# A change to a kernel

A Trainium2 kernel in raw Bass. Each change is traced through the code before it is run; then its result is given, and at the end why.

## The inputs

From the reference program:

~~~python
kernel_name = 'mk_rec_standalone_d1_rec_r8_c9d8d2'
_drawn_inputs = setup_inputs
def setup_inputs(seed: int=0):
    np.random.seed(seed)
    _w = jnp.asarray
    def _rec_inputs():
        import jax
        import jax.numpy as jnp
        _rk = jax.random.key(seed)
        r_x = -0.0002422 + 0.999987 * jax.random.normal(jax.random.fold_in(_rk, 1), (2048, 50, 32), jnp.float32)
        return r_x
    r_x = _rec_inputs()
    def _L0_rec_setup():
        import jax, jax.numpy as jnp
        import numpy as np
        B, N, D, T, HOPS = (2048, 50, 32, 2, 1)
        key = jax.random.key(seed)
        ks = jax.random.split(key, 12)
        s = 0.05
        return {'x': jax.random.normal(ks[0], (B, N, D), jnp.float32), 'masker_param': jax.random.normal(ks[1], (T, N * D, N * N), jnp.float32) * s, 'masker_bias': jax.random.normal(ks[2], (T, N * N), jnp.float32) * s, 'weight': jax.random.normal(ks[3], (HOPS, D, D), jnp.float32) * s, 'w_ih': jax.random.normal(ks[4], (3 * D, D), jnp.float32) * s, 'w_hh': jax.random.normal(ks[5], (3 * D, D), jnp.float32) * s, 'b_ih': jax.random.normal(ks[6], (3 * D,), jnp.float32) * s, 'b_hh': jax.random.normal(ks[7], (3 * D,), jnp.float32) * s, 'bn_gamma': jnp.ones((T * N * D,), jnp.float32), 'bn_beta': jnp.zeros((T * N * D,), jnp.float32), 'ln_gamma': jnp.ones((T, N, D), jnp.float32), 'ln_beta': jnp.zeros((T, N, D), jnp.float32), 'attn_w': jax.random.normal(ks[8], (1, D), jnp.float32) * s, 'attn_b': jax.random.normal(ks[9], (1,), jnp.float32) * s}
    _L0_rec_all = _L0_rec_setup()
    _L0_rec_in = {k: v for k, v in _L0_rec_all.items() if k in ('masker_param', 'masker_bias', 'weight', 'w_ih', 'w_hh', 'b_ih', 'b_hh', 'bn_gamma', 'bn_beta', 'ln_gamma', 'ln_beta', 'attn_w', 'attn_b')}
    del _L0_rec_all
    return {'r_x': r_x, 'L0_rec_masker_param': _L0_rec_in['masker_param'], 'L0_rec_masker_bias': _L0_rec_in['masker_bias'], 'L0_rec_weight': _L0_rec_in['weight'], 'L0_rec_w_ih': _L0_rec_in['w_ih'], 'L0_rec_w_hh': _L0_rec_in['w_hh'], 'L0_rec_b_ih': _L0_rec_in['b_ih'], 'L0_rec_b_hh': _L0_rec_in['b_hh'], 'L0_rec_bn_gamma': _L0_rec_in['bn_gamma'], 'L0_rec_bn_beta': _L0_rec_in['bn_beta'], 'L0_rec_ln_gamma': _L0_rec_in['ln_gamma'], 'L0_rec_ln_beta': _L0_rec_in['ln_beta'], 'L0_rec_attn_w': _L0_rec_in['attn_w'], 'L0_rec_attn_b': _L0_rec_in['attn_b']}
def setup_inputs(seed=0):
    import zlib
    import numpy as np
    out = dict(_drawn_inputs(seed))
    spreads = {'L0_rec_bn_gamma': (1.0, 0.2),
     'L0_rec_bn_beta': (0.0, 0.1),
     'L0_rec_ln_gamma': (1.0, 0.2),
     'L0_rec_ln_beta': (0.0, 0.1)}
    factors = {'L0_rec_masker_param': 4.958,
     'L0_rec_masker_bias': 8.0,
     'L0_rec_b_ih': 5.531,
     'L0_rec_b_hh': 5.806}
    for name, (base, spread) in spreads.items():
        noise = np.random.default_rng([zlib.crc32(name.encode()), seed]).standard_normal(out[name].shape)
        drawn = base * np.exp(spread * noise) if base else spread * noise
        out[name] = jnp.asarray(drawn.astype(out[name].dtype))
    for name, factor in factors.items():
        out[name] = (out[name] * factor).astype(out[name].dtype)
    return out
~~~

## The kernel

This version passes the check below. Parts that the changes do not touch are left out, as marked.

~~~python
import math
import concourse.bass as bass
from concourse import mybir
from collections import namedtuple
from contextlib import ExitStack
fp32 = mybir.dt.float32
fp32r = mybir.dt.float32r
ALU = mybir.AluOpType
ACT = mybir.ActivationFunctionType
AX = mybir.AxisListType
B, N, D, T = 2048, 50, 32, 2
TN = T * N
P = 128
TILES = B // P
KX = N * D
KF = KX // P
KR = KX - KF * P
assert 2 * KR == P
KC = KF + 1
BIAS_HI = KR + 32
KLAST = BIAS_HI + 1
GN = 10
GW = GN * N
# ... lines 24 to 28 left out
RK = 125
AK = GW // RK
assert AK * RK == GW and AK * P == 512
SH = P // 2
# ... lines 33 to 47 left out
TC = TN // TPARTS
R_G, Z_G, N_G = 0, 1, 2
RZ_W, N_W = 0, 1
FQ = P // D
FC = TN // FQ
F = TN * D
CB = 4
# ... lines 55 to 62 stand in the diff
Shared = namedtuple("Shared", "adj xs xg wd wd_hi wd_lo wT4 wih whh4 biases bias h stats ident quarter score_mask square_mask "
                              "fold_out par aw ab rowpar t_mask weights_loaded wd_ready bias_ready adj_loaded xg_loaded at_stored "
                              "early_loaded h_loaded")
LINE = 128
SBUF_WORDS = 53208
def aligned(at):
    return at + (96 - at) % LINE
# ... lines 70 to 74 left out
AT_EARLY = 47904
AT_WEIGHTS = 51744
# ... lines 77 to 80 left out
    def __init__(self, place, at, end=SBUF_WORDS):
        self.place, self.at, self.end = place, at, end
# ... lines 83 to 87 left out
def load_adj(sp, shared, adjT, tile, r=0):
    for half in range(2):
        sp.dma_start(shared.adj[r][N * half:N * half + N], adjT[tile, :, SH * half:SH * half + SH].rearrange("(c m) s -> m c s", m=N)
                     ).then_inc(shared.adj_loaded[r], 16)
def load_xs(sp, shared, ins, tile, r=0):
    sp.dma_start(shared.xs[r][:], ins["xz"][tile]).then_inc(shared.adj_loaded[r], 16)
def load_xg(eng, shared, ins, tile, r=0):
    eng.dma_start(shared.xg[:, r], ins["xg"][tile]).then_inc(shared.xg_loaded[r], 16)
def stage1(nc, place, psum, ins, adjT, shared):
    xT, W, ident_d = ins["xT"], ins["W"], ins["ident"]
    with ExitStack() as ctx:
        sem = lambda name: ctx.enter_context(nc.semaphore(name))
# ... lines 100 to 103 left out
        sb = free.take
        x_raw = sb("x_raw", [P, KC + 1, P])
        w_hi = sb("w_hi", [P, KC, GW], fp32r)
        w_lo = sb("w_lo", [P, KC, GW], fp32r)
        ident = sb("ident_sb", [P, P])
        u = sb("u", [P, 2, GN, N])
        an = sb("an", [P, 2, GN, N])
        rows = sb("rows", [P, 3, GN])
        at = sb("at", [RK, 2, AK, P])
        assert free.at <= AT_WEIGHTS
        x_loaded, ident_loaded = [sem("x_loaded0"), sem("x_loaded1")], sem("ident_loaded")
        w_loaded = [sem(f"w_loaded{i}") for i in range(NU)]
        x_hi_ready, x_ready = sem("x_hi_ready"), sem("x_ready")
        w_hi_ready, w_ready, w_used = sem("w_hi_ready"), sem("w_ready"), sem("w_used")
        mm_done, u_ready, an_ready = sem("mm_done"), sem("u_ready"), sem("an_ready")
        tr_done, at_ready = sem("tr_done"), sem("at_ready")
        at_stored = shared.at_stored
        dve_step = sem("dve_step")
        g_product, zeroed, blocks_ready, wd_hi_ready = sem("g_product"), sem("zeroed"), sem("blocks_ready"), sem("wd_hi_ready")
# ... lines 123 to 127 left out
        block = ctx.enter_context(nc.Block())
        @block.sync
        def _(sp):
            def load_x(bt, half):
                if bt >= 1:
                    sp.wait_ge(x_ready, 2 * bt - 1 + half)
                k0, k1 = XHALVES[half]
                sp.dma_start(x_raw[:, k0:k1, :], xT[bt, :, k0:k1, :]).then_inc(x_loaded[half], 16)
            def load_w(i, group, after):
                if after is not None:
                    sp.wait_ge(w_ready, after)
# ... lines 139 to 149 left out
            sp.dma_start(ident[:, :], ident_d).then_inc(ident_loaded, 16)
            for dst, src in ((shared.wT4, "wT4"), (shared.wih, "wihT"), (shared.whh4, "whhT4"), (shared.biases, "biases")):
                sp.dma_start(dst[:], ins[src]).then_inc(shared.weights_loaded, 16)
            for blk in range(BLOCKS):
                for it, group in p1_iters(sp, blk):
                    for w in range(BLK):
# ... lines 156 to 174 left out
                        if isinstance(it, int) and it == ITERS - 1:
                            if w == 0:
                                sp.wait_ge(w_ready, ITERS * NU)
# ... lines 178 to 198 left out
        def split_x_lo(dve, bt, half):
# ... lines 200 to 202 left out
            last = nc.vector.tensor_tensor(x_lo[:, w, k0:k1, :], x_raw[:, k0:k1, :], x_hi[:, w, k0:k1, :].bitcast(fp32),
# ... lines 204 to 406 left out
def stage2(nc, sb, at_arena, psum, ins, adjT, hF, shared):
    with ExitStack() as ctx:
        sem = lambda name: ctx.enter_context(nc.semaphore(name))
        stats, ident = shared.stats, shared.ident
        adj, xs, xg, bias, wd_hi, wd_lo = shared.adj, shared.xs, shared.xg, shared.bias, shared.wd_hi, shared.wd_lo
# ... lines 412 to 440 left out
        batches = [(c, min(c + 4, FC)) for c in range(0, FC, 4)]
        assert len(batches) == ROUNDS - 1
        block = ctx.enter_context(nc.Block())
        @block.sync
        def _(sp):
            def iteration(it, more):
                for r in range(2):
                    tile = it * 2 + r
                    if more:
                        sp.wait_ge(ax_done, (tile + 1) * ROUNDS)
                        load_adj(sp, shared, adjT, tile + 2, r)
                        load_xs(sp, shared, ins, tile + 2, r)
            sp.dma_start(ident[:], ins["ident"]).then_inc(ident_loaded, 16)
            load_xg(sp, shared, ins, 1, 1)
            load_adj(sp, shared, adjT, 1, 1)
            load_xs(sp, shared, ins, 1, 1)
            for c2 in range(2):
                sp.wait_ge(shared.at_stored[c2], 16 * (ITERS * BLK // 2))
            iteration(0, True)
            for dst, src in early_loads(shared, ins):
                sp.dma_start(dst, src).then_inc(shared.early_loaded, 16)
            with sp.Fori(1, TILES // 2 - 1) as it:
                iteration(it, True)
            sp.wait_ge(ax_done, (TILES - 1) * ROUNDS)
            for n in range(len(batches)):
                sp.wait_ge(hC_stored[n], 16 * CB)
            for n in range(EARLY_SETS):
                load_set(sp, shared, hF, 0, n)
            for n in range(len(batches)):
                sp.wait_ge(hC_stored[n], 16 * TILES)
# ... lines 471 to 537 left out
        def _(dve):
# ... lines 539 to 550 left out
            def finish(it, s):
                r, q = divmod(s, ROUNDS)
                base = (it * S + s) * 2
                dve.wait_ge(n_ready, it * S + s + 1)
                diff, n_gate = n_in[:, s % 2], n_bank(s)
                x_b = xg[:, r, q].unsqueeze(1).to_broadcast([P, T, N * QB])
                nc.vector.tensor_tensor(by_masker(diff), x_b, by_masker(n_gate), ALU.subtract).then_inc(d_step, 1)
                dve.wait_ge(d_step, base + 1)
                dve.wait_ge(z_ready, it * S + s + 1)
                nc.vector.tensor_tensor(diff, diff, z_bank, ALU.mult).then_inc(d_step, 1)
                dve.wait_ge(d_step, base + 2)
                nc.vector.tensor_tensor(hG[:, r, :, q * QB:(q + 1) * QB], diff.rearrange("p (c g) -> p c g", g=QB),
                                        n_gate.rearrange("p (c g) -> p c g", g=QB), ALU.add).then_inc(h_ready, 1)
            def statistics(tile, n):
                dve.wait_ge(hC_ready, tile * len(batches) + n + 1)
                c0, c1 = batches[n]
                for c in range(c0, c1):
                    last = nc.vector.bn_stats(stats[:, bass.ds(tile, 1), c, :].rearrange("p i v -> p (i v)"),
# ... lines 569 to 602 left out
        def _(pool):
            TT = nc.gpsimd.tensor_tensor
            def x_lo(tile, r):
                for k in range(XPARTS):
                    pool.wait_ge(xg_hi_ready, tile * XPARTS + k + 1)
                    g = slice(k * XG, (k + 1) * XG)
                    TT(xg_lo[:, r, g], xg[:, r, g], xg_hi[:, r, g].bitcast(fp32), ALU.subtract).then_inc(xg_ready, 1)
            x_lo(0, 0)
            x_lo(1, 1)
            with pool.Fori(0, TILES // 2 - 1) as it:
                x_lo(it * 2 + 2, 0)
                x_lo(it * 2 + 3, 1)
        @block.tensor
        def _(pe):
            pe.wait_ge(wd_ready, 1)
            def aggregate(s):
                r, q = divmod(s, ROUNDS)
                out_ = ax_bank(s).rearrange("p (c g) -> p c g", g=QB)
                for gi in range(QB):
                    for i in range(2):
                        b = 32 * i + q * QB + gi
                        last = nc.tensor.matmul(out_[SH * i:SH * i + SH, :, gi], xs[r][:, b, :], adj[r][:, :, b], start=True, stop=True)
                last.then_inc(ax_done, 1)
            def gates(it, s, more):
# ... lines 627 to 642 left out
                wait(pe, r_ready, it * S + s)
                wait(pe, z_ready, it * S + s)
                for w, m, first, final in terms(RZ_W):
                    for pair in range(2):
                        half = slice(SH * pair, SH * pair + SH)
                        last = nc.tensor.matmul(rz_bank(pair), w[half], m[half], start=first, stop=final)
                last.then_inc(rz_done, 1)
                if q and (r or not (isinstance(it, int) and it == 0)):
                    turn_chunks(it * 2 + r - 1, q - 1)
                wait(pe, h_ready, it * S + s - 1)
                for w, m, first, final in terms(N_W):
                    last = nc.tensor.matmul(n_bank(s), w, m, start=first, stop=final)
                last.then_inc(gates_done, 1)
            def turn_chunks(tile, n):
                c0, c1 = batches[n]
                pe.wait_ge(hT_ready, tile * TPARTS + (c1 * FQ + TC - 1) // TC)
                wait(pe, hC_ready, tile * len(batches) + (n - 1 if isinstance(tile, int) and tile == TILES - 1 and n else n))
                features = hT[:].rearrange("p c d -> p (c d)")
                for c in range(c0, c1):
                    last = nc.tensor.transpose(turn_bank(tile, n)[:, (c - c0) * P:(c - c0 + 1) * P],
                                               features[:, c * P:(c + 1) * P], ident[:])
                last.then_inc(turned, 1)
# ... lines 665 to 682 left out
def stage3(nc, sb, spare, psum, ins, hF, shared, out):
    with ExitStack() as ctx:
        sem = lambda name: ctx.enter_context(nc.semaphore(name))
        SW = 4 * QR
        stats, ident, quarter, score_mask, square_mask, fold_out = (shared.stats, shared.ident, shared.quarter, shared.score_mask,
                                                                    shared.square_mask, shared.fold_out)
        par, aw, ab, rowpar, t_mask = shared.par, shared.aw, shared.ab, shared.rowpar, shared.t_mask
# ... lines 690 to 701 stand in the diff
        score_cols = sb("score_cols", [P, FC, D])
        pool_cols = sb("pool_cols", [P, FC + 1, D])
# ... lines 704 to 732 stand in the diff
        wT_done, wT_ready, w_hi_ready, w_lo_ready = sem("wT_done"), sem("wT_ready"), sem("w_hi_ready"), sem("w_lo_ready")
        wb_done, pr_ready, pr_used = sem("wb_done"), sem("pr_ready"), sem("pr_used")
        o_ready, res_done, res_ready = sem("o_ready"), sem("res_done"), sem("res_ready")
# ... lines 736 to 742 stand in the diff
        order = [j * QC + i for i in range(QC) for j in range(4) if j * QC + i < FC]
# ... lines 744 to 755 stand in the diff
                for n in range(first, QC):
                    if i >= 2:
                        sp.wait_ge(pr_ready, FC * (i - 2) + 1 + max(order.index(c) for c in SETS[n][1]))
                    load_set(sp, shared, hF, i, n)
            def store(sp, i):
# ... lines 761 to 769 stand in the diff
                store(sp, i - 2)
            for i in (NBLK - 2, NBLK - 1):
                store(sp, i)
            for p in range(2):
                sp.wait_ge(stored[p], 16 * (NBLK // 2))
        @block.vector
        def _(dve):
            n = [0]
            def step(ins_):
                n[0] += 1
                ins_.then_inc(step_done, 1)
                dve.wait_ge(step_done, n[0])
            V = nc.vector
            parts = stats[:].rearrange("p i c (a v) -> p i c a v", a=2)
            part_mean, part_dev = parts[:, :, :, :, 1], parts[:, :, :, :, 2]
# ... lines 785 to 792 stand in the diff
            step(V.tensor_tensor(mdev, mdev, mdev, ALU.mult))
            step(V.scalar_tensor_tensor(out=mdev, in0=mdev, scalar=P / 2, in1=part_dev, op0=ALU.mult, op1=ALU.add))
            step(V.tensor_reduce(var[:], by_chunk(mdev), AX.XY, ALU.add))
            assert n[0] == ST_VARF
            dve.wait_ge(shared.early_loaded, 16 * len(early_loads(shared, ins)))
            step(V.tensor_tensor(LA[:], par[:, 2], aw[:].to_broadcast([P, FC]), ALU.mult))
# ... lines 799 to 801 left out
            dve.wait_ge(std_done, 1)
# ... lines 803 to 806 left out
            step(V.tensor_reduce(sums[:, 1:2], C[:], AX.X, ALU.add))
            step(V.tensor_tensor(CLA[:], C[:], LA[:], ALU.mult))
            dve.wait_ge(k_done, 1)
            step(V.tensor_scalar(c0[:], k_bank[:, 3 * SW:3 * SW + 1], 1.0 / F, None, ALU.mult))
            step(V.tensor_scalar(Csq[:], C[:], c0[:], None, ALU.subtract))
            assert n[0] == ST_CSQ
# ... lines 813 to 829 stand in the diff
            m = [0]
            def rstep(ins_):
                m[0] += 1
                ins_.then_inc(row_step, 1)
            def last_step():
                dve.wait_ge(row_step, m[0])
            def softmax(i):
                dve.wait_ge(qt_done, i + 1)
                rows = qt_bank.rearrange("p (s j r) -> p s j r", s=CB, j=4)
                s1, s2, nm, dm, dm2, v0, v1, std_, rs = (st[:, k] for k in range(9))
# ... lines 840 to 860 left out
                V.tensor_tensor(scores(0), rows[:, :, :, 0:QR],
                                K[:, 2].rearrange("p (j r) -> p j r", j=4).unsqueeze(1).to_broadcast([P, CB, 4, QR]),
                                ALU.add).then_inc(qt_read, 1)
# ... lines 864 to 867 left out
                dve.wait_ge(qt_read, i + 1)
# ... lines 869 to 881 left out
                nodes = lambda ap: ap.rearrange("p s (t n) -> p s t n", t=T)
                spread_t = lambda ap: ap.unsqueeze(3).to_broadcast([P, CB, T, N])
# ... lines 884 to 887 left out
                V.tensor_tensor(nodes(sc[:, 1, :, 0:TN]), live, spread_t(mx[:, 0]), ALU.subtract).then_inc(shifted, 1)
                yield
                dve.wait_ge(exp_ready, i + 1)
                ex = nodes(sc[:, 2, :, 0:TN])
                rstep(V.tensor_reduce(mx[:, 1], ex, AX.X, ALU.add))
                yield
                last_step()
# ... lines 895 to 907 stand in the diff
                    g = i * FC + k
                    dve.wait_ge(wb_done, g + 1)
                    wait(dve, pr_used, g - PR_BUFS + 1)
                    V.scalar_tensor_tensor(out=pr[:, g % PR_BUFS], in0=h_of(i, c), scalar=nmu[:, c:c + 1], in1=wb_bank(k),
                                           op0=ALU.add, op1=ALU.mult).then_inc(pr_ready, 1)
                    if k >= POOL_FIRST:
                        for _ in range(2):
# ... lines 915 to 927 stand in the diff
            act.wait_ge(step_done, 2)
            nc.scalar.activation(warm[:], eps[:], ACT.Sqrt)
            act.wait_ge(step_done, ST_VARF)
            nc.scalar.activation(std[:], var[:], ACT.Sqrt, scale=1.0 / B, bias=eps[:]).then_inc(std_done, 1)
            act.wait_ge(step_done, ST_CSQ)
# ... lines 933 to 967 stand in the diff
                nc.scalar.copy(O_sb[:], o_bank).then_inc(o_ready, 1)
            def result(i):
                act.wait_ge(res_done, i + 1)
# ... lines 971 to 1032 stand in the diff
                    wait(pe, qs_ready, i)
# ... lines 1034 to 1067 stand in the diff
                before = first - len(batches[n - 1])
# ... lines 1069 to 1076 stand in the diff
                if k == 0:
                    wait(pe, o_ready, i)
                parts = [(0, c), (1, FC)] if c == half else [(int(c > half), c)]
                for t, col in parts:
                    j = 2 * t + c % 2
                    in_group = [x for x in order if x % 2 == c % 2 and (x <= half if t == 0 else x >= half)]
# ... lines 1083 to 1130 stand in the diff
    adjT = nc.dram_tensor("adjT", [TILES, TN * N, P], fp32, kind="Internal").ap()
    hF = nc.dram_tensor("hF", [TILES, P, FC, P], fp32, kind="Internal").ap()
    with nc.psum_tensor("psum", [P, 8 * BANK], fp32) as psum:
        with ExitStack() as ctx:
            base = -(-nc.sbuf_base // 32) * 32
            assert (base + 4 * aligned(0)) % 512 == 0
            ctx.enter_context(nc.sbuf_tensor("all_sbuf", [P, SBUF_WORDS], fp32))
            place = lambda name, shape, at, dt=fp32: nc.alloc_sbuf_tensor_at(name, shape, dt, offset=base + 4 * at)
            sem = lambda name: ctx.enter_context(nc.semaphore(name))
# ... lines 1140 to 1144 left out
            early = Bump(place, AT_EARLY, AT_WEIGHTS)
            shared = Shared(
# ... lines 1147 to 1154 left out
                fold_out=early.take("fold_out_sb", [P, T * D]), aw=early.take("awF_sb", [P, 1]), ab=early.take("abF_sb", [P, 1]),
                rowpar=early.take("rowpar_sb", [TN, 3, D]), t_mask=early.take("t_mask_sb", [TN, T]),
                weights_loaded=sem("weights_loaded"), wd_ready=sem("wd_ready"), bias_ready=sem("bias_ready"),
                adj_loaded=[sem("adj_loaded0"), sem("adj_loaded1")], xg_loaded=[sem("xg_loaded0"), sem("xg_loaded1")],
                at_stored=[sem("at_stored0"), sem("at_stored1")], early_loaded=sem("early_loaded"),
                h_loaded=[[sem(f"h_loaded{p}{i}") for i in range(QC)] for p in range(2)])
            stage1(nc, place, psum, ins, adjT, shared)
            stage2(nc, rest.take, in_arena.take, psum, ins, adjT, hF, shared)
            stage3(nc, Bump(place, AT_XG, AT_EARLY).take, Bump(place, AT_WEIGHTS).take, psum, ins, hF, shared, out)
def masks(np, dtype):
    q, d = np.divmod(np.arange(P), D)
    c, r, tn = np.arange(FC), np.arange(D), np.arange(TN)
# ... lines 1167 to 1172 stand in the diff
        "score_mask": r == FQ * (c % QC)[None, :, None] + q[:, None, None],
# ... lines 1174 to 1180 stand in the diff
    return {name: a.astype(dtype) for name, a in found.items()}
def kernel(r_x, L0_rec_masker_param, L0_rec_masker_bias, L0_rec_weight, L0_rec_w_ih, L0_rec_w_hh, L0_rec_b_ih, L0_rec_b_hh,
           L0_rec_bn_gamma, L0_rec_bn_beta, L0_rec_ln_gamma, L0_rec_ln_beta, L0_rec_attn_w, L0_rec_attn_b):
    import numpy as np
    import concourse.bacc as bacc
    from concourse.bass_utils import run_bass_kernel_spmd
    x = np.asarray(r_x)
    to = lambda a: np.asarray(a)
# ... lines 1189 to 1196 left out
        return np.stack([np.concatenate([a[0], z], axis=-1), np.concatenate([z, a[1]], axis=-1)], axis=1).reshape(TILES, 2 * N, SH, 2 * D)
    arrays = {
# ... lines 1199 to 1201 left out
        "ident": np.eye(P, dtype=x.dtype),
        "xz": pairs(x),
        "xg": x.reshape(TILES, 4, ROUNDS, QB, N, D).transpose(0, 1, 5, 2, 4, 3).reshape(TILES, P, ROUNDS, N * QB),
        "wT4": np.tile(to(L0_rec_weight)[0].T, (1, 4)),
        "wihT": to(L0_rec_w_ih).T,
        "whhT4": np.tile(to(L0_rec_w_hh).T, (4, 1)),
        "biases": np.tile(gates, (4, 1, 1)),
# ... lines 1209 to 1214 stand in the diff
    }
    arrays = {name: np.ascontiguousarray(a) for name, a in arrays.items()}
    nc = bacc.Bacc("TRN2", target_bir_lowering=False, num_devices=1)
    ins = {name: nc.dram_tensor(name, a.shape, mybir.dt.from_np(a.dtype), kind="ExternalInput").ap() for name, a in arrays.items()}
    out = nc.dram_tensor("out", [T * D, B], fp32, kind="ExternalOutput").ap()
    program(nc, ins, out)
    result = run_bass_kernel_spmd(nc, [arrays], core_ids=[0])
    return np.ascontiguousarray(result.results[0]["out"].T)
~~~

## The check

Each version is built for the chip and then run in the instruction-level simulator with its race detector on. The run must end, and the outputs must be finite and agree with the reference within bounds. A version can fail by a data race, a semaphore race, a deadlock, NaN or inf, wrong values, a read of memory that it has not written, or a refusal by the build. The simulator fills memory that was never written with NaN and refuses most reads of bytes that still belong to an earlier tile.

## Change 1, to the kernel above

~~~diff
--- before.py
+++ after.py
@@ -55,8 +55,10 @@
 CW = CB * P
 QC = (FC + 3) // 4
 QR = FQ * QC
-PR_BUFS = 6
-SQ_BUFS = 4
+PR_BUFS = 7
+SQ_BUFS = 8
+SQD_BUFS = 2
+HB = 64
 def wait(eng, sem, value):
     if not (isinstance(value, int) and value <= 0):
         eng.wait_ge(sem, value)
@@ -690,12 +692,16 @@
         ones = sb("ones_sb", [P, P])
         warm = sb("warm3", [P, 1])
         pool_mask = sb("pool_mask_sb", [P, FC + 1, D])
-        spread = sb("spread_sb", [TN, FC, P], fp32r)
-        rowblk = sb("rowblk", [TN, 3, T, D])
+        spread = sb("spread_sb", [P, FC + 1, P], fp32r)
+        rowblk = sb("rowblk", [TN, 2, T, D])
+        rowdup = sb("rowdup_sb", [P, 2, T, D])
+        rowblk0 = sb("rowblk0", [P, T, T, D])
         eps = sb("eps3", [P, 1])
         mu, var, std, inv = (sb(n, [P, FC]) for n in ("mu_sb", "var_sb", "bnstd_sb", "inv_sb"))
         nmu, A, Amu, C, Csq = (sb(n, [P, FC]) for n in ("nmu_sb", "A_sb", "Amu_sb", "C_sb", "Csq_sb"))
-        LA, ALA, CLA, LBA, ALG = (sb(n, [P, FC]) for n in ("LA_sb", "ALA_sb", "CLA_sb", "LBA_sb", "ALG_sb"))
+        ALA, ALG = (sb(n, [P, FC]) for n in ("ALA_sb", "ALG_sb"))
+        row_of = sb("row_of", [P, 3, FC])
+        LA, LBA, CLA = (row_of[:, k] for k in range(3))
         sums = sb("sums_sb", [P, 2])
         c0 = sb("c0_sb", [P, 1])
         csum = sb("csum_sb", [P, 1])
@@ -704,29 +710,28 @@
         K = sb("K_sb", [P, 3, SW])
         def h_of(i, c):
             return shared.h[:, i % 2, PLACE_OF[c], :]
-        spread_raw = shared.h[0:TN, 1].rearrange("p c b -> p (c b)")[:, 0:FC * P]
         sq = sb("sq3", [P, SQ_BUFS, CW])
-        sqp = sb("sqp3", [P, SQ_BUFS, CW])
-        acc = sb("acc3", [P, CW])
         pr = sb("pr3", [P, PR_BUFS, CW])
+        spread_raw = pr[:].rearrange("p b c -> p (b c)")[:, 0:(FC + 1) * P]
         qs = sb("qs", [P, CW])
         mdev = pr[:].rearrange("p b c -> p (b c)")[:, 0:2 * TILES * FC].rearrange("p (i c a) -> p i c a", i=TILES, a=2)
         st = sb("row_stats", [P, 9, CB])
         sc = sb("sc3", [P, 3, CB, SW])
         mx = sb("mx3", [P, 3, CB, T])
-        w = sb("w3", [P, 3, CB, TN])
-        wT = sb("wT3", [TN, 3, CW])
-        w_hi = sb("w_hi3", [TN, CW], fp32r)
-        w_lo = sb("w_lo3", [TN, CW], fp32r)
+        w0 = sb("w03", [P, CB, T, HB])
+        w = sb("w3", [P, 2, CB, TN])
+        gain = sb("gain3", [P, 2, CB, T])
+        wT = sb("wT3", [TN, 2, CW])
+        w1 = sb("w13", [P, T, CW], fp32r)
         O_sb = sb("O_sb", [P, CW])
-        mark = sb("mark3", [1, 1])
+        sqd = (qs[:], O_sb[:])
         res = spare("res3", [T * D, 2, CW])
-        loaded = sem("loaded3")
-        step_done, std_done, spread_ready = sem("step_done"), sem("std_done"), sem("spread_ready")
+        mask_loaded, spread_loaded = sem("mask_loaded"), sem("spread_loaded")
+        step_done, std_done = sem("step_done"), sem("std_done")
         k_done, cols_ready = sem("k_done"), sem("cols_ready")
         h_loaded = shared.h_loaded
-        sq_ready, sq_used, sums_done = sem("sq_ready"), sem("sq_used"), sem("sums_done")
-        sqp_ready, sqp_used, acc_ready = sem("sqp_ready"), sem("sqp_used"), sem("acc_ready")
+        sq_ready, sq_used = sem("sq_ready"), sem("sq_used")
+        sqd_ready, sqd_used = sem("sqd_ready"), sem("sqd_used")
         qs_ready, qt_done, qt_read = sem("qs_ready"), sem("qt_done"), sem("qt_read")
         var_ready, rstd_ready, shifted, exp_ready, w_ready = (sem(n) for n in ("var_ready", "rstd_ready", "shifted", "exp_ready", "w3_ready"))
         row_step = sem("row_step")
@@ -736,7 +741,8 @@
         stored = [sem("stored0"), sem("stored1")]
         bank = lambda b, cols=CW, rows=P: psum[0:rows, b * BANK:b * BANK + cols]
         q_bank, qt_bank, o_bank, res_bank = bank(0), bank(1), bank(5), bank(6, rows=T * D)
-        wT_bank = lambda k: bank((1, 6, 1)[k], rows=TN)
+        w0_bank = lambda t: bank((1, 7)[t])
+        wT_bank = lambda k: bank((6, 1)[k - 1], rows=TN)
         wb_bank = lambda k: bank((2, 3, 4, 7)[place[k]])
         k_bank = psum[:, 7 * BANK:8 * BANK]
         NBLK = TILES // CB
@@ -744,12 +750,14 @@
         half = FC // 2
         batches = [[k for k, c in enumerate(order) if c % QC == n] for n in range(QC)]
         place = [order[k] // QC for k in range(FC)]
-        on_pe = [k for k in range(FC) if place[k] >= 2]
-        on_pool = [k for k in range(FC) if place[k] < 2]
-        EARLY = 4
-        POOL_FIRST = batches[QC - EARLY][0]
+        on_dve = [k for k in range(FC) if k % 3 == 2]
+        on_act = [k for k in range(FC) if k % 3 != 2]
+        last_of = [max(k for k in range(FC) if place[k] == j) for j in range(4)]
+        EARLY, FILL = 5, 3
+        POOL_FIRST = batches[QC - EARLY][1]
+        def square_slot(i, k):
+            return on_act.index(k) if i == 0 else len(on_act) + (i - 1) * FC + k
         block = ctx.enter_context(nc.Block())
-        loads = [(spread_raw, ins["spread"]), (pool_mask[:], ins["pool_mask"])]
         @block.sync
         def _(sp):
             def load_h(i, first=0):
@@ -761,9 +769,10 @@
                 sp.wait_ge(res_ready, i + 1)
                 sp.dma_start(out[:, i * CW:(i + 1) * CW], res[:, i % 2]).then_inc(stored[i % 2], 16)
             load_h(0, EARLY_SETS)
-            for dst, src in loads:
-                sp.dma_start(dst, src).then_inc(loaded, 16)
-            sp.wait_ge(spread_ready, 1)
+            sp.dma_start(pool_mask[:], ins["pool_mask"]).then_inc(mask_loaded, 16)
+            sp.dma_start(rowdup[:], ins["rowdup"]).then_inc(mask_loaded, 16)
+            sp.wait_ge(step_done, ST_VARF)
+            sp.dma_start(spread_raw, ins["spread"]).then_inc(spread_loaded, 16)
             load_h(1)
             for i in range(2, NBLK):
                 load_h(i)
@@ -785,8 +794,6 @@
             by_chunk = lambda ap: ap.rearrange("p i c a -> p c i a")
             step(V.memset(ones[:], 1.0))
             step(V.memset(eps[:], EPS))
-            step(V.memset(K[:], 0.0))
-            step(V.memset(rowblk[:], 0.0))
             step(V.tensor_reduce(mu[:], by_chunk(part_mean), AX.XY, ALU.add))
             step(V.tensor_scalar(mu[:], mu[:], 1.0 / (2 * TILES), None, ALU.mult))
             step(V.tensor_tensor(mdev, part_mean, mu[:].unsqueeze(1).unsqueeze(3).to_broadcast([P, TILES, FC, 2]), ALU.subtract))
@@ -813,17 +820,28 @@
             step(V.tensor_tensor(ALA[:], A[:], LA[:], ALU.mult))
             step(V.tensor_tensor(score_cols[:], score_mask[:], ALA[:].unsqueeze(2).to_broadcast([P, FC, D]), ALU.mult))
             V.tensor_copy(score_cols[:, :, QR:QR + 1], A[:].unsqueeze(2)).then_inc(cols_ready, 1)
+            for idx, k in enumerate(on_dve):
+                c, buf = order[k], sqd[idx % SQD_BUFS]
+                dve.wait_ge(h_loaded[0][c % QC], 16 * CB)
+                wait(dve, sqd_used, idx - SQD_BUFS + 1)
+                step(V.tensor_scalar(buf, h_of(0, c), A[:, c:c + 1], Csq[:, c:c + 1], ALU.mult, ALU.add))
+                V.tensor_tensor(buf, buf, buf, ALU.mult).then_inc(sqd_ready, 1)
+            step(V.memset(K[:], 0.0))
+            step(V.memset(rowblk0[:], 0.0))
+            step(V.memset(w0[:], 0.0))
             step(V.tensor_tensor(ALG[:], A[:], par[:, 2], ALU.mult))
-            dve.wait_ge(loaded, 16 * len(loads))
-            step(V.tensor_tensor(pool_cols[:, 0:FC], pool_mask[:, 0:FC], ALG[:].unsqueeze(2).to_broadcast([P, FC, D]), ALU.mult))
-            step(V.tensor_tensor(pool_cols[:, FC], pool_mask[:, FC], ALG[:, half:half + 1].to_broadcast([P, D]), ALU.mult))
-            step(V.tensor_tensor(rowpar[:, 0], rowpar[:, 0], rowpar[:, 1], ALU.mult))
-            for t in range(T):
-                step(V.tensor_tensor(rowblk[:, :, t], rowpar[:], t_mask[:, t:t + 1].unsqueeze(2).to_broadcast([TN, 3, D]), ALU.mult))
             dve.wait_ge(k_done, 2)
             step(V.tensor_copy(K[:, :, 0:TN], k_bank[:, 0:3 * SW].rearrange("p (k c) -> p k c", k=3)[:, :, 0:TN]))
             step(V.tensor_scalar(K[:, 1], K[:, 1], ab[:], None, ALU.add))
-            V.tensor_copy(csum[:], k_bank[:, 3 * SW + 1:3 * SW + 2]).then_inc(cols_ready, 1)
+            step(V.tensor_copy(csum[:], k_bank[:, 3 * SW + 1:3 * SW + 2]))
+            dve.wait_ge(mask_loaded, 32)
+            step(V.tensor_tensor(pool_cols[:, 0:FC], pool_mask[:, 0:FC], ALG[:].unsqueeze(2).to_broadcast([P, FC, D]), ALU.mult))
+            step(V.tensor_tensor(pool_cols[:, FC], pool_mask[:, FC], ALG[:, half:half + 1].to_broadcast([P, D]), ALU.mult))
+            for t in range(T):
+                step(V.tensor_tensor(rowblk[:, :, t], rowpar[:, 1:3], t_mask[:, t:t + 1].unsqueeze(2).to_broadcast([TN, 2, D]), ALU.mult))
+                step(V.tensor_tensor(rowblk0[:, t, t], rowdup[:, 0, t], rowdup[:, 1, t], ALU.mult))
+            dve.wait_ge(spread_loaded, 16)
+            V.tensor_copy(spread[:].rearrange("p c f -> p (c f)"), spread_raw).then_inc(cols_ready, 1)
             dve.wait_ge(cols_ready, 2)
             def per_row(ap, width=SW):
                 return ap.unsqueeze(2).to_broadcast([P, CB, width])
@@ -895,13 +913,17 @@
                 rstep(V.reciprocal(mx[:, 2], mx[:, 1]))
                 yield
                 last_step()
-                rstep(V.tensor_tensor(nodes(w[:, 2]), ex, spread_t(mx[:, 2]), ALU.mult))
-                yield
-                last_step()
-                V.tensor_tensor(w[:, 0], w[:, 2], per_row(rs, TN), ALU.mult).then_inc(w_ready, 1)
-                yield
-                dve.wait_ge(w_ready, 2 * i + 1)
-                V.tensor_tensor(w[:, 1], w[:, 0], per_row(nm, TN), ALU.mult).then_inc(w_ready, 1)
+                rstep(V.tensor_tensor(gain[:, 0], mx[:, 2], per_row(rs, T), ALU.mult))
+                yield
+                last_step()
+                V.tensor_tensor(w0[:, :, :, 0:N], ex, spread_t(gain[:, 0]), ALU.mult).then_inc(w_ready, 1)
+                yield
+                V.tensor_tensor(nodes(w[:, 1]), ex, spread_t(mx[:, 2]), ALU.mult).then_inc(w_ready, 1)
+                yield
+                rstep(V.tensor_tensor(gain[:, 1], gain[:, 0], per_row(nm, T), ALU.mult))
+                yield
+                last_step()
+                V.tensor_tensor(nodes(w[:, 0]), ex, spread_t(gain[:, 1]), ALU.mult).then_inc(w_ready, 1)
             def pool(i):
                 next_steps = softmax(i + 1) if i + 1 < NBLK else iter(())
                 for k, c in enumerate(order):
@@ -915,13 +937,14 @@
                             next(next_steps, None)
                 for _ in next_steps:
                     pass
-            def low_weights(i):
-                dve.wait_ge(w_hi_ready, i + 1)
-                V.tensor_tensor(w_lo[:], wT_bank(0), w_hi[:].bitcast(fp32), ALU.subtract).then_inc(w_lo_ready, 1)
+            def low_weights(i, t):
+                dve.wait_ge(w_hi_ready, T * i + t + 1)
+                V.tensor_tensor(w1[HB:P, t], w0_bank(t)[HB:P], w1[HB:P, t].bitcast(fp32), ALU.subtract).then_inc(w_lo_ready, 1)
             for _ in softmax(0):
                 pass
             for i in range(NBLK):
-                low_weights(i)
+                for t in range(T):
+                    low_weights(i, t)
                 pool(i)
         @block.scalar
         def _(act):
@@ -933,35 +956,28 @@
             def square(i, k):
                 c = order[k]
                 act.wait_ge(h_loaded[i % 2][c % QC], 16 * CB * (i // 2 + 1))
-                if k in on_pe:
-                    g = i * len(on_pe) + on_pe.index(k)
-                    wait(act, sq_used, g - SQ_BUFS + 1)
-                    nc.scalar.activation(sq[:, g % SQ_BUFS], h_of(i, c), ACT.Square, bias=Csq[:, c:c + 1],
-                                         scale=A[:, c:c + 1]).then_inc(sq_ready, 1)
-                else:
-                    g = i * len(on_pool) + on_pool.index(k)
-                    wait(act, sqp_used, g - SQ_BUFS + 1)
-                    nc.scalar.activation(sqp[:, g % SQ_BUFS], h_of(i, c), ACT.Square, bias=Csq[:, c:c + 1],
-                                         scale=A[:, c:c + 1]).then_inc(sqp_ready, 1)
+                g = square_slot(i, k)
+                wait(act, sq_used, g - SQ_BUFS + 1)
+                nc.scalar.activation(sq[:, g % SQ_BUFS], h_of(i, c), ACT.Square, bias=Csq[:, c:c + 1],
+                                     scale=A[:, c:c + 1]).then_inc(sq_ready, 1)
             def squares(i, *which):
                 for n in which if i < NBLK else ():
                     for k in batches[n]:
-                        square(i, k)
+                        if i or k in on_act:
+                            square(i, k)
             def copy_sums(i):
-                act.wait_ge(sums_done, i + 1)
+                act.wait_ge(sq_used, square_slot(i, FC - 1) + 1)
+                act.wait_ge(sqd_used, len(on_dve))
                 wait(act, qt_done, i)
                 nc.scalar.copy(qs[:], q_bank).then_inc(qs_ready, 1)
-            def high_weights(i):
-                act.wait_ge(wT_done, 3 * i + 1)
+            def high_weights(i, t):
+                act.wait_ge(wT_done, 4 * i + t + 1)
                 wait(act, wb_done, FC * i)
-                nc.scalar.copy(w_hi[:], wT_bank(0)).then_inc(w_hi_ready, 1)
-            def copy_weights(i, *which):
-                for k in which:
-                    act.wait_ge(wT_done, 3 * i + k + 1)
-                    if k == 0:
-                        act.wait_ge(w_lo_ready, i + 1)
-                        wait(act, res_done, i)
-                    nc.scalar.copy(wT[:, k], wT_bank(k)).then_inc(wT_ready, 1)
+                nc.scalar.copy(w1[:, t], w0_bank(t)).then_inc(w_hi_ready, 1)
+            def copy_weights(i, k):
+                act.wait_ge(wT_done, 4 * i + (4 if k == 1 else 3))
+                wait(act, res_done, i)
+                nc.scalar.copy(wT[:, k - 1], wT_bank(k)).then_inc(wT_ready, 1)
             def copy_pooled(i):
                 act.wait_ge(pr_used, FC * (i + 1))
                 wait(act, res_done, i)
@@ -971,62 +987,40 @@
                 if i >= 2:
                     act.wait_ge(stored[i % 2], 16 * (i // 2))
                 nc.scalar.copy(res[:, i % 2], res_bank).then_inc(res_ready, 1)
-            def softmax(i):
+            def softmax(i, late):
                 copy_sums(i)
-                squares(i + 1, 0, 1)
                 act.wait_ge(var_ready, i + 1)
                 nc.scalar.activation(st[:, 7], st[:, 6], ACT.Sqrt, bias=eps[:]).then_inc(rstd_ready, 1)
-                squares(i + 1, 2)
+                squares(i + 1, 0, 1)
                 act.wait_ge(shifted, i + 1)
                 nc.scalar.activation(sc[:, 2, :, 0:TN], sc[:, 1, :, 0:TN], ACT.Exp).then_inc(exp_ready, 1)
-                squares(i + 1, 3)
-                high_weights(i)
-            squares(0, 0, 1)
-            act.wait_ge(loaded, 16 * len(loads))
-            nc.scalar.copy(spread[:].rearrange("p c f -> p (c f)"), spread_raw).then_inc(spread_ready, 1)
-            squares(0, *range(2, QC))
-            softmax(0)
+                squares(i + 1, *range(2, late))
+                for t in range(T):
+                    high_weights(i, t)
+            squares(0, *range(QC))
+            softmax(0, FILL)
             for i in range(NBLK):
+                squares(i + 1, *range(FILL if i == 0 else EARLY, EARLY + 1))
+                copy_weights(i, 2)
                 if i:
                     result(i - 1)
-                copy_weights(i, 0)
-                squares(i + 1, EARLY)
-                copy_weights(i, 1, 2)
                 squares(i + 1, *range(EARLY + 1, QC))
+                copy_weights(i, 1)
                 if i + 1 < NBLK:
-                    softmax(i + 1)
+                    softmax(i + 1, EARLY)
                 copy_pooled(i)
             result(NBLK - 1)
-        @block.gpsimd
-        def _(pool):
-            n = len(on_pool)
-            def gather(i):
-                wait(pool, sums_done, i)
-                for m in range(1, n):
-                    g = i * n + m
-                    pool.wait_ge(sqp_ready, g + 1)
-                    a, b = sqp[:, (g - 1) % SQ_BUFS] if m == 1 else acc[:], sqp[:, g % SQ_BUFS]
-                    if m > 1:
-                        pool.wait_ge(sqp_used, g)
-                    last = nc.gpsimd.tensor_tensor(acc[:], a, b, ALU.add)
-                    last.then_inc(sqp_used, 2 if m == 1 else 1)
-                pool.wait_ge(sqp_used, (i + 1) * n)
-                nc.gpsimd.memset(mark[:], 0.0).then_inc(acc_ready, 1)
-            for i in range(NBLK):
-                gather(i)
         @block.tensor
         def _(pe):
             MM = nc.tensor.matmul
             pe.wait_ge(step_done, ST_LA)
-            def k_row(k, src):
-                for q in range(FQ):
-                    MM(k_bank[:, k * SW + q:k * SW + q + FQ * (FC - 1) + 1:FQ], quarter[:, q], src[:], start=True, stop=True)
+            rows_of_k = k_bank[:, 0:3 * SW].rearrange("p (k c) -> p k c", k=3)
             MM(k_bank[:, 3 * SW:3 * SW + 1], ones[:], sums[:, 0:1], start=True, stop=True).then_inc(k_done, 1)
             pe.wait_ge(step_done, ST_CSQ)
-            k_row(0, LA)
-            k_row(1, LBA)
-            k_row(2, CLA)
-            MM(k_bank[:, 3 * SW + 1:3 * SW + 2], ones[:], sums[:, 1:2], start=True, stop=True).then_inc(k_done, 1)
+            MM(k_bank[:, 3 * SW + 1:3 * SW + 2], ones[:], sums[:, 1:2], start=True, stop=True)
+            for q in range(FQ):
+                last = MM(rows_of_k[:, :, q:q + FQ * (FC - 1) + 1:FQ], quarter[:, q], row_of[:], start=True, stop=True)
+            last.then_inc(k_done, 1)
             pe.wait_ge(cols_ready, 1)
             def sums_of(i, n):
                 if n == 0:
@@ -1034,34 +1028,41 @@
                 for k in batches[n]:
                     c, j = order[k], place[k]
                     pe.wait_ge(h_loaded[i % 2][c % QC], 16 * CB * (i // 2 + 1))
-                    MM(q_bank[D * j:D * j + D, :], score_cols[:, c], h_of(i, c), start=n == 0, stop=n == QC - 1 and 0 < j < 2)
+                    MM(q_bank[D * j:D * j + D, :], score_cols[:, c], h_of(i, c), start=n == 0, stop=False)
                 for k in batches[n]:
-                    c, j = order[k], place[k]
-                    if k in on_pe:
-                        g = i * len(on_pe) + on_pe.index(k)
+                    j = place[k]
+                    if i == 0 and k in on_dve:
+                        idx = on_dve.index(k)
+                        pe.wait_ge(sqd_ready, idx + 1)
+                        MM(q_bank[D * j:D * j + D, :], square_mask[:], sqd[idx % SQD_BUFS], start=False, stop=k == last_of[j]).then_inc(sqd_used, 1)
+                    else:
+                        g = square_slot(i, k)
                         pe.wait_ge(sq_ready, g + 1)
-                        MM(q_bank[D * j:D * j + D, :], square_mask[:], sq[:, g % SQ_BUFS], start=False,
-                           stop=k + 1 == FC or (j == 3 and c == FC - 1)).then_inc(sq_used, 1)
-            def close_sums(i):
-                pe.wait_ge(acc_ready, i + 1)
-                MM(q_bank[0:D, :], square_mask[:], acc[:], start=False, stop=True).then_inc(sums_done, 1)
+                        MM(q_bank[D * j:D * j + D, :], square_mask[:], sq[:, g % SQ_BUFS], start=False, stop=k == last_of[j]).then_inc(sq_used, 1)
             def turn_sums(i):
                 pe.wait_ge(qs_ready, i + 1)
                 wait(pe, qt_read, i)
-                wait(pe, wT_ready, 3 * i)
+                wait(pe, wT_ready, 2 * i - 1)
                 for s in range(CB):
                     last = nc.tensor.transpose(qt_bank[:, s * P:(s + 1) * P], qs[:, s * P:(s + 1) * P], ident[:])
                 last.then_inc(qt_done, 1)
+            def turn_first(i):
+                pe.wait_ge(w_ready, 3 * i + 1)
+                pe.wait_ge(qt_read, i + 1)
+                for t in range(T):
+                    for s in range(CB):
+                        nc.tensor.transpose(w0_bank(t)[0:HB, s * P:(s + 1) * P], w0[:, s, t], ident[:])
+                        last = MM(w0_bank(t)[HB:P, s * P:(s + 1) * P], w0[:, s, t], ident[:], start=True, stop=True)
+                    last.then_inc(wT_done, 1)
             def turn_weights(i, k):
-                pe.wait_ge(w_ready, 2 * i + (1 if k == 0 else 2))
-                if k == 0:
-                    pe.wait_ge(qt_read, i + 1)
-                elif k == 1:
+                if k == 1:
+                    pe.wait_ge(w_ready, 3 * i + 3)
                     wait(pe, res_ready, i)
                 else:
-                    pe.wait_ge(wT_ready, 3 * i + 1)
+                    pe.wait_ge(w_ready, 3 * i + 2)
+                    pe.wait_ge(w_lo_ready, T * i + 1)
                 for s in range(CB):
-                    last = nc.tensor.transpose(wT_bank(k)[:, s * P:(s + 1) * P], w[:, k, s], ident[:])
+                    last = nc.tensor.transpose(wT_bank(k)[:, s * P:(s + 1) * P], w[:, k - 1, s], ident[:])
                 last.then_inc(wT_done, 1)
             def spread_weights(i, n):
                 first = i * FC + batches[n][0]
@@ -1069,8 +1070,12 @@
                 for k in batches[n]:
                     c = order[k]
                     wait(pe, pr_ready, min(before + place[k] + 1, first))
-                    MM(wb_bank(k), spread[:, c], w_lo[:], start=True, stop=False)
-                    MM(wb_bank(k), spread[:, c], w_hi[:], start=False, stop=True).then_inc(wb_done, 1)
+                    if n == 0:
+                        pe.wait_ge(w_lo_ready, T * i + (1 if c < half else 2))
+                    if c == half:
+                        MM(wb_bank(k), spread[:, FC], w1[:, 1], start=True, stop=False)
+                    last = MM(wb_bank(k), spread[:, c], w1[:, int(c > half)], start=c != half, stop=True)
+                    last.then_inc(wb_done, 1)
             def pool_chunk(i, k):
                 g, c = i * FC + k, order[k]
                 pe.wait_ge(pr_ready, g + 1)
@@ -1083,48 +1088,51 @@
                     last = MM(o_bank[D * j:D * j + D, :], pool_cols[:, col], pr[:, g % PR_BUFS],
                               start=c == in_group[0], stop=c == in_group[-1])
                 last.then_inc(pr_used, 1)
-            def finish(i):
-                last = None
+            def rows(i):
+                pe.wait_ge(wT_ready, 2 * i + 2)
+                for t in range(T):
+                    MM(res_bank, rowblk0[:, t].rearrange("p t d -> p (t d)"), w1[:, t].bitcast(fp32), start=t == 0, stop=False)
+                for k in (1, 2):
+                    MM(res_bank, rowblk[:, k - 1].rearrange("p t d -> p (t d)"), wT[:, k - 1], start=False, stop=False)
+            def fold(i):
                 pe.wait_ge(o_ready, i + 1)
-                pe.wait_ge(wT_ready, 3 * i + 3)
-                wait(pe, res_ready, i)
-                MM(res_bank, fold_out[:], O_sb[:], start=True, stop=False)
-                for k in range(3):
-                    last = MM(res_bank, rowblk[:, k].rearrange("p t d -> p (t d)"), wT[:, k], start=False, stop=k == 2)
-                last.then_inc(res_done, 1)
+                MM(res_bank, fold_out[:], O_sb[:], start=False, stop=True).then_inc(res_done, 1)
             for n in range(QC):
                 sums_of(0, n)
-            close_sums(0)
             turn_sums(0)
-            for n in range(EARLY):
+            for n in range(FILL):
                 sums_of(1, n)
             pe.wait_ge(cols_ready, 2)
-            turn_weights(0, 0)
+            turn_first(0)
             for i in range(NBLK):
-                pe.wait_ge(w_lo_ready, i + 1)
                 for n in range(QC):
                     spread_weights(i, n)
+                    if n == 0:
+                        if i:
+                            fold(i - 1)
+                        turn_weights(i, 2)
                     if n == 1:
                         turn_weights(i, 1)
-                        turn_weights(i, 2)
                     if n == QC - EARLY and i + 1 < NBLK:
                         turn_sums(i + 1)
                     if n < QC - EARLY:
                         if i + 1 < NBLK:
+                            for early in range(FILL, EARLY) if i == 0 and n == 0 else ():
+                                sums_of(1, early)
                             sums_of(i + 1, EARLY + n)
                     elif i + 2 < NBLK:
                         sums_of(i + 2, n - (QC - EARLY))
                     if n:
                         for k in batches[n - 1]:
                             pool_chunk(i, k)
-                    if n == QC - EARLY - 1 and i + 1 < NBLK:
-                        close_sums(i + 1)
+                    if n == QC - 3:
+                        rows(i)
                 if i + 1 < NBLK:
-                    turn_weights(i + 1, 0)
+                    turn_first(i + 1)
                 for k in batches[QC - 1]:
                     pool_chunk(i, k)
-                finish(i)
-ST_VARF = 4 + 6
+            fold(NBLK - 1)
+ST_VARF = 2 + 6
 ST_LA = ST_VARF + 3
 ST_CSQ = ST_LA + 9
 def program(nc, ins, out):
@@ -1167,6 +1175,7 @@
     masker = (FQ * c[None, :] + q[:, None]) // N
     pool = (d[:, None, None] == r) & np.ones((P, FC + 1, 1), bool)
     mixed = FC // 2
+    c_of, t_of = np.append(c, mixed), np.append((c > mixed).astype(int), 1)
     pool[:, mixed] &= (masker[:, mixed] == 0)[:, None]
     pool[:, FC] &= (masker[:, mixed] == 1)[:, None]
     found = {
@@ -1174,7 +1183,8 @@
         "square_mask": (r == QR + 1) & np.ones((P, 1), bool),
         "pool_mask": pool,
         "quarter": (q[:, None, None] == np.arange(FQ)[:, None]) & np.ones((1, 1, P), bool),
-        "spread": (tn[:, None, None] == FQ * c[:, None] + q).reshape(TN, FC * P),
+        "spread": np.tile((N * t_of[None, :, None] + np.arange(P // 2)[:, None, None] == FQ * c_of[None, :, None] + q)
+                          & (np.arange(P // 2) < N)[:, None, None], (2, 1, 1)).reshape(P, (FC + 1) * P),
         "fold_out": (q[:, None] // 2 == np.arange(T * D) // D) & (d[:, None] == np.arange(T * D) % D),
         "t_mask": tn[:, None] // N == np.arange(T),
     }
@@ -1209,6 +1219,8 @@
         "par": np.stack([to(a).reshape(FC, FQ, D).transpose(1, 2, 0).reshape(P, FC)
                          for a in (L0_rec_bn_gamma, L0_rec_bn_beta, L0_rec_ln_gamma, L0_rec_ln_beta)], axis=1),
         "rowpar": np.stack([to(a).reshape(TN, D) for a in (L0_rec_bn_beta, L0_rec_ln_gamma, L0_rec_ln_beta)], axis=1),
+        "rowdup": np.tile(np.pad(np.stack([to(a).reshape(T, N, D).transpose(1, 0, 2) for a in (L0_rec_bn_beta, L0_rec_ln_gamma)], axis=1),
+                                 ((0, HB - N), (0, 0), (0, 0), (0, 0))), (2, 1, 1, 1)),
         "aw": np.tile(to(L0_rec_attn_w).reshape(D, 1), (FQ, 1)),
         "attn_b": to(L0_rec_attn_b).reshape(1),
         **masks(np, x.dtype),
~~~

### Trace

1. Hunks in order.
- Constants: PR_BUFS 7, SQ_BUFS 8, SQD_BUFS 2, HB 64.
- Buffers: spread becomes [P, 26, P]; rowdup, rowblk0, row_of, w0, gain, w1 are new; sqp, acc, mark, w_hi, w_lo go; spread_raw moves from h to pr; sqd aliases qs and O_sb.
- Semaphores and banks: mask_loaded, spread_loaded, sqd_*; w0 uses banks 1 and 7, wT uses 6 and 1.
- Schedule: on_dve, on_act, last_of, EARLY 5, FILL 3.
- SP: new loads and a wait on step_done.
- DVE: squares for block 0, later setup, a new softmax tail, an in-place low_weights.
- ACT: reordered squares and copies. Pool block removed.
- PE: merged k rows, turn_first, rows and fold split. ST_VARF is 8.
- Host: spread doubled, rowdup added.

2. Numbers: FC 25, QC 7, NBLK 4, half 12. Batches are k 0-3, 4-7, 8-11, 12-15, 16-18, 19-21, 22-24. on_dve = 2,5,8,11,14,17,20,23; on_act has 17. last_of = 22, 23, 24, 15. POOL_FIRST = 9. Space: spread +128, rowblk -64, rowdup and rowblk0 +256, w0 and w against the old w +112, gain +16, wT -512, sq +2048, sqp -2048, acc -512, pr +512. The sum falls slightly, so there is no pressure.

3. Does ST_VARF match? The steps are ones, eps, mu twice, mdev, its square, part_dev, var: 8, guarded by `assert n[0] == ST_VARF`. spread_raw needs 26*128 = 3328 of the 3584 words of pr. mdev (800 words) is last read by step 8, and SP waits `step_done, ST_VARF`. DVE copies spread before any pr write. The alias holds.

4. k rows: columns q, q+4, ..., q+96 in three groups of 112 receive the 75 columns of row_of, so 0..99 are written before `K[:, :, 0:TN]` is copied. Column 336 is read for c0 before ST_CSQ, and PE writes bank 7 again only after that. LBA's write is left out; the old code read it after the same wait.

5. Block 0 squares on DVE: idx 2 rewrites qs after `sqd_used` 1, which PE raises after reading idx 0. The step between the two operations waits. PE consumes in k order, having waited for cols_ready 1, which DVE raises before the loop. So DVE and PE do not block each other. qs is then overwritten by copy_sums(0) after sq_used 17 (slot of k=24 is 16) and sqd_used 8. For i=1 the threshold is 17+24+1 = 42, all of blocks 0 and 1. O_sb is written later still.

6. q_bank: score matmuls start only at n==0, each in its own quadrant. Stops fall on 22, 23, 24, 15, each the last write of its quadrant. The next block waits `qs_ready`.

7. Weight doubling. w0 columns 50..63 come from `V.memset(w0[:], 0.0)`. Transpose fills partitions 0..63 and the identity matmul 64..127, both M=64, in different quadrants, with no open group there. ACT rounds all 128 rows into w1; DVE replaces rows 64..127 by the residual from PSUM and SBUF, both starting at 64, one PSUM input. spread has the same row pattern twice, so the product is hi plus lo. Chunk 12: t=0 gives n=48,49 for q 0,1; column 25 gives n=0,1 for q 2,3; the two matmuls form one start/stop pair. The values agree.

8. Row terms: rowblk0 holds beta*ln_gamma on the diagonal t, over doubled rows, so hi and lo both add. w[:,0] = ex*gain1 pairs with rowpar 1, w[:,1] = softmax with rowpar 2. The old order is preserved under k-1. rowdup has shape (128,2,T,D) with zero padding.

9. Banks 1 and 7. turn_first(i) follows qt_read i+1 on bank 1. On bank 7 the last user in block i-1 is k=15, whose DVE read precedes pr_ready for k=21, already awaited by PE's pool_chunk; for i=0, cols_ready 2 follows the K and csum reads. ACT reads after wT_done 4i+t+1, DVE after w_hi_ready. turn_weights(i,2) waits `w_lo_ready, T * i + 1`; spread of k=3 (c=21) waits 2i+2. turn_sums(i) waits wT_ready 2i-1, the k=2 copy of block i-1, which ACT now does first. No two engines meet in a bank.

10. Bank 6. turn_weights(i,1) waits res_ready i; rows(i) at n=4 waits wT_ready 2i+2, so ACT has finished reading; fold(i) comes at n==0 of the next block, before the next write there. The open group is not cleared. Last trip: fold(3) follows the loop.

11. Reuse of w1 and ex. high_weights(i) waits wb_done FC*i; rows(i-1) at n=4 precedes that last spread matmul, and the Trainium skill's TensorE page says matmuls complete in program order. ex is read last by w[:,0]; ACT's next Exp comes after copy_weights(i,1), which waited wT_done 4i+4, raised by PE after w_ready 3i+3. w[:,1] and w[:,0] are read by PE at n=0 and n=1, before the wb_done of k=9 that DVE has met when it rewrites them. gain1 and gain0 pass through last_step.

12. Can the new order deadlock? Block i, n=0: spread, fold(i-1) (copy_pooled(i-1) is earlier on ACT), turn_weights(i,2), then sums_of(i+1,5), whose squares ACT issues before copy_weights(i,2). For i=0 ACT issues 10 squares there with 8 slots; PE reaches sums_of(1,3) without ACT's copies. n=1: turn_weights(i,1) needs result(i-1), which needs fold; sums_of(i+1,6) has squares ahead of copy_weights(i,1). n=2: turn_sums(i+1) follows copy_sums(i+1); DVE waits for it at k=9, while spread n=2 asks pr_ready of 8 at most.

13. Exp waits behind squares(i+2,0,1): 8 squares into 8 slots freed by copy_sums, and h of batch 1 needs pr for k=7, which DVE has passed. The load's set layout is left out; the per-QC semaphores index c%QC. n=6: sums_of(i+2,4) needs pr k=18, and spread asks for k=21, allowed by pr_used 15 with 19 done. turn_first(i+1) before the last pool: k=24 needs pr_used 18 of 22. No cycle appears.

14. Removed waits: sums_done, acc_ready, sqp_* and spread_ready have no printed user left. load_h(1) no longer shares bytes with spread_raw. mask_loaded is awaited at its full 32.

15. Nothing printed fails. The riskiest access is turn_first's write of bank 7 beside the DVE and spread traffic there; `pe.wait_ge(w_lo_ready, T * i + (1 if c < half else 2))` and the pool chunks' pr_ready waits close it. The remaining risk is in unseen lines. The forecast is a pass.

Verdict before the run: it passes the check (chance of passing: 85 in 100).

### Result

The version deadlocked.

~~~text
DeadlockException: Deadlock detected!
simulate(): machine quiescent with 44 timeline(s) still parked — deadlock:
  core 0 I-7748: parked on SemWait { wait: SyncWait { sync_type: semaphore, id: 199, ant_name: Some("pr_ready"), wait_mode: sem_ge_imm, wait_value: Some(12), wait_reg: None }, receive_overhead_ns: 0 }
  core 0 I-8018: parked on SemWait { wait: SyncWait { sync_type: semaphore, id: 200, ant_name: Some("pr_used"), wait_mode: sem_ge_imm, wait_value: Some(5), wait_reg: None }, receive_overhead_ns: 7 }
  core 0 I-8558: parked on SemWait { wait: SyncWait { sync_type: semaphore, id: 188, ant_name: Some("var_ready"), wait_mode: sem_ge_imm, wait_value: Some(2), wait_reg: None }, receive_overhead_ns: 8 }
  core 0 I-9080: parked on SemWait { wait: SyncWait { sync_type: semaphore, id: 181, ant_name: Some("sq_ready"), wait_mode: sem_ge_imm, wait_value: Some(43), wait_reg: None }, receive_overhead_ns: 29 }
[cut]
~~~

## Trying a fix

The cut message shows SP at `pr_ready` 12, DVE at `pr_used` 5, ACT at `var_ready` 2 and PE at `sq_ready` 43. Slot 42 is `square_slot(2, 0)`. In block 0 at n=2 PE issues `turn_sums(1)`, then `sums_of(2, 0)`, and only then the pool chunks k=4 to 7. DVE stands at k=11, whose buffer needs chunk 4 pooled; it has taken two softmax steps each at k=9 and 10, likely too few to raise `var_ready`. The change put `squares(i + 1, 0, 1)` behind that wait in ACT's `softmax`, closing the cycle. SP only follows DVE. With PE's order and DVE's softmax steps left alone, the repair has to supply block 2's first squares without `var_ready`. Pooling earlier on PE would reorder PE's schedule; restoring this one ACT line leaves EARLY 5 and the rest alone.

~~~diff
--- before.py
+++ after.py
@@ -990,7 +990,7 @@
             def softmax(i, late):
                 copy_sums(i)
+                squares(i + 1, 0, 1)
                 act.wait_ge(var_ready, i + 1)
                 nc.scalar.activation(st[:, 7], st[:, 6], ACT.Sqrt, bias=eps[:]).then_inc(rstd_ready, 1)
-                squares(i + 1, 0, 1)
                 act.wait_ge(shifted, i + 1)
                 nc.scalar.activation(sc[:, 2, :, 0:TN], sc[:, 1, :, 0:TN], ACT.Exp).then_inc(exp_ready, 1)
~~~

After `copy_sums(1)` all 42 squares are used, so eight squares fit eight slots. Their h sets likely need `pr_ready` 4 and 8, which DVE has passed. PE then finishes `sums_of(2, 0)`, pools k=4 to 7 and frees DVE; `rstd_ready` no longer lies on that path. Block 1 repeats the order, and later squares find slots freed at n=2 to 4. No buffer or space total changes. The remaining risk is a race that the deadlock hid, or a left-out softmax line. Chance of passing: 82 in 100.

The patched version passed the check.

The run confirms that, with PE's order and DVE's softmax steps as they are, block 2's first squares must not stand behind `var_ready`; the patched version was not run on a chip. The patch cures the fault but gives up the change's Sqrt ahead of the squares. Batch 1 moved too, though `sums_of(2, 1)` comes after the pooling of k 4 to 7.

## Why change 1 failed

Each engine stops at its first unmet wait, so a ring slot that only a later call of the consumer frees must not be needed for that consumer's present wait. This comes from the code and the message. Before the change, ACT issued `squares(i + 1, 0, 1)` ahead of its `var_ready` wait, so PE's next sums needed no softmax progress on DVE. These are real semaphore waits, so a chip would hang too (not run).

The trace in hindsight. Step 12 went wrong. Its n=2 trip reads "turn_sums(i+1) follows copy_sums(i+1); DVE waits for it at k=9" and stops before the next PE call, `sums_of(i + 2, n - (QC - EARLY))`. Step 13 then says "Exp waits behind squares(i+2,0,1)" and counts slots, but overlooks that `act.wait_ge(var_ready, i + 1)` now precedes those squares.

The printed order already showed the danger: DVE's `wait(dve, pr_used, g - PR_BUFS + 1)` depends on pool chunks that PE issues only after that `sums_of`. Step 13's "No cycle appears" is false, and so is step 15's pass. Whether DVE raises `var_ready` before that slot wait turns on yields in left-out lines, which should have been named as the deciding count; the message, with ACT parked at `var_ready` 2 and DVE at `pr_used` 5, shows that it did not. The slot and `pr_ready` counts in steps 5, 12 and 13 recount correctly. The patched version changes only ACT's order and leaves those counts as they were.

To carry over. When a change moves work behind a wait on one engine, follow that wait's producer through its ring-slot limit to the consumer, and check whether the consumer's queue needs the moved work's result ahead of freeing the slot.
